# A change to a kernel

A Trainium2 kernel in raw Bass. Each change is traced through the code before it is run; then its result is given, and at the end why.

## The inputs

The reference program's inputs, by name, type and shape:

~~~text
x: float32 [12500, 64]
src: int32 [212500]
dst: int32 [212500]
edge_attr_32: float32 [212500, 32]
edge_type_200: int32 [212500]
L0_gnn_r: float32 [200, 64]
L0_gnn_W: float32 [64, 64]
L1_gnn_W1: float32 [64, 160]
L1_gnn_b1: float32 [64]
L1_gnn_W2: float32 [64, 64]
L1_gnn_b2: float32 [64]
L1_gnn_w_ih: float32 [192, 64]
L1_gnn_w_hh: float32 [192, 64]
L1_gnn_b_ih: float32 [192]
L1_gnn_b_hh: float32 [192]
L2_gnn_W1: float32 [64, 128]
L2_gnn_b1: float32 [128]
L2_gnn_W2: float32 [128, 64]
L2_gnn_b2: float32 [64]
L2_gnn_eps: float32 [1]
L3_gnn_W_l: float32 [64, 64]
L3_gnn_b_l: float32 [64]
L3_gnn_W_r: float32 [64, 64]
~~~

## The kernel

This version passes the check below. Parts that the changes do not touch are left out, as marked.

~~~python
from contextlib import ExitStack
import concourse.bass as bass
from concourse import mybir
ALU = mybir.AluOpType
ACT = mybir.ActivationFunctionType
AX_X = mybir.AxisListType.X
F32 = mybir.dt.float32
BF16 = mybir.dt.bfloat16
I32 = mybir.dt.int32
P = 128
N_NODES = 12500
N_EDGES = 212500
F = 64
EDGE_F = 32
HID = 128
J = 104
NP = J * P
JG = 4
GN = JG * P
GROUPS = J // JG
CHUNKS = 4
JC = J // CHUNKS
# ... lines 23 to 28 left out
EP = TILES * P
# ... lines 30 to 33 left out
EPS = 1e-5
# ... lines 35 to 38 left out
assert GROUPS % 2 == 0 and J % CHUNKS == 0 and PAD_NODE + P <= NP <= PACK * P and HALF <= P
def need(eng, sem, value):
    if not (isinstance(value, int) and value <= 0):
        eng.wait_ge(sem, value)
def first_then_loop(eng, n):
# ... lines 44 to 50 stand in the diff
            return c.enter_context(nc.sbuf_tensor(name, shape, dt))
        def psum(c, name, shape, dt=F32):
            return c.enter_context(nc.psum_tensor(name, shape, dt))
        def lasting_sem(name):
            return ctx.enter_context(nc.semaphore(name))
        stage_sems = []
        def sem(name):
            stage_sems.append(nc.alloc_semaphore(name=name))
            return stage_sems[-1]
# ... lines 60 to 66 left out
        h2_tab = nc.dram_tensor("h2_tab", [NP, F], F32).ap()
# ... lines 68 to 72 left out
        x_nm = sb(ctx, "x_nm", [P, J, F])
        h_nm = sb(ctx, "h_nm", [P, J, F])
        acc_t = sb(ctx, "acc_t", [P, NP])
# ... lines 76 to 81 left out
        rcnt = sb(ctx, "rcnt", [P, J])
# ... lines 83 to 86 left out
        ident = sb(ctx, "ident", [P, P])
        identb = sb(ctx, "identb", [P, P], BF16)
        iotab = sb(ctx, "iotab", [P, P], BF16)
        pidx = sb(ctx, "pidx", [P, 1])
        spare_row = sb(ctx, "spare_row", [P, 1])
        earlier = sb(ctx, "earlier", [P, P])
        zero_t = sb(ctx, "zero_t", [P, P])
# ... lines 94 to 102 stand in the diff
        b22_sb = sb(ctx, "b22_sb", [P, F])
        eps1 = sb(ctx, "eps1", [P, 1])
        wl3_sb = sb(ctx, "wl3_sb", [F, F])
        wr3_sb = sb(ctx, "wr3_sb", [F + 1, F])
        passed = lasting_sem("passed")
        def hold(eng, semaphore, value):
            if not (isinstance(value, int) and value <= 0):
                eng.wait_ge(semaphore, value)
                eng.sem_inc(passed, 1)
        slot_done = [[lasting_sem(f"slot_done{b}_{k}") for k in range(K)] for b in range(2)]
# ... lines 113 to 168 stand in the diff
        with ExitStack() as ph:
            norm = Norm(ph, 0, dinv)
            cols_i = sb(ph, "cols_i", [P, 2, TILES], I32)
            hi_b = sb(ph, "hi_b", [P, TILES], BF16)
            one_lo = sb(ph, "one_lo", [P, 2, P, K], BF16)
            one_hi = sb(ph, "one_hi", [P, 2, J, K], BF16)
            iota_k = sb(ph, "iota_k", [P, P, K], BF16)
# ... lines 176 to 182 stand in the diff
            rows = sb(ph, "rows", [1, 5, SUPERS])
            deg = sb(ph, "deg", [P, 3, J])
# ... lines 185 to 190 stand in the diff
            ranges_ready, ranges_turned, range_cols, ranges_spread = (
                sem("ranges_ready"), sem("ranges_turned"), sem("range_cols"), sem("ranges_spread"))
# ... lines 193 to 198 stand in the diff
                    sp.dma_start(cols_i[:, 0, :], src_cols).then_inc(ids_in, 16)
                    sp.dma_start(cols_i[:, 1, :], dst_cols).then_inc(ids_in, 16)
                    sp.dma_start(x_nm[:, :, :], by_node(x_in)).then_inc(x_loaded, 16)
                    sp.wait_ge(zeros_ready, 1)
                    for k in range(PARTS):
                        sp.dma_start(parts[k].rearrange("(p j) f -> p (j f)", p=P),
                                     acc_t[:, 0:(J + 1) * F]).then_inc(zeroed, 16)
# ... lines 206 to 208 left out
                def _(pool):
                    pool.iota(iota_i[:, :], [[1, P]], base=0, channel_multiplier=0).then_inc(iotas, 1)
                    pool.iota(pidx_i[:, :], [[1, 1]], base=0, channel_multiplier=1).then_inc(iotas, 1)
                    pool.memset(zero_b[:, :], 0.0).then_inc(zero_ready, 1)
                    pool.memset(zero_t[:, :], 0.0).then_inc(zero_ready, 1)
# ... lines 214 to 232 stand in the diff
                    def step(ins):
                        nonlocal n
                        n += 1
                        ins.then_inc(prep, 1)
# ... lines 237 to 242 left out
                    step(dve.tensor_copy(iota_k[:, :, :], iotab[:, :, None].to_broadcast([P, P, K])))
                    step(dve.tensor_scalar(ident[:, :], iotab[:, :], pidx[:, 0:1], None, ALU.is_equal))
                    step(dve.tensor_scalar(identb[:, :], iotab[:, :], pidx[:, 0:1], None, ALU.is_equal))
                    step(dve.tensor_scalar(earlier[:, :], iotab[:, :], pidx[:, 0:1], None, ALU.is_lt))
# ... lines 247 to 255 stand in the diff
                    step(dve.tensor_copy(dstf[:, 0:TILES], cols_i[:, 1, :]))
                    settled()
# ... lines 258 to 268 left out
                    dve.tensor_reduce(range_p[:, 0, :], by_step, AX_X, ALU.min).then_inc(ranges_ready, 1)
                    dve.tensor_reduce(range_p[:, 1, :], by_step, AX_X, ALU.max).then_inc(ranges_ready, 1)
# ... lines 271 to 331 left out
                def _(pe):
# ... lines 333 to 340 left out
                    pe.matmul(ps_deg[:, 0:J], identb[:, :], zero_b[:, 0:J], start=True, stop=False,
                              skip_group_check=True)
                    for i in first_then_loop(pe, HALF):
                        for b in range(2):
# ... lines 345 to 347 left out
                            for k in range(K):
                                last = pe.matmul(ps_deg[:, 0:J], one_lo[:, b, :, k], one_hi[:, b, :, k], start=False,
                                                 stop=False, skip_group_check=True)
                            last.then_inc(counted, 1)
                    pe.wait_ge(range_cols, 1)
                    for c in range(2):
                        for row, column in enumerate((0, 2, 3)):
                            last = pe.matmul(ps_b[:, row, c * P:c * P + HALF],
# ... lines 356 to 361 stand in the diff
        def window_parts(i, b, eng, table=meta):
            return window_parts_of(2 * i + b, eng, table)
        def before(eng, s):
            return eng.value_load(cumx[0:1, bass.ds(s, 1)], min_val=0, max_val=SUPERS * P)
        def further(eng, base, w):
            return nc.s_assert_within(base + (w + 1) * P, 0, BASE_MAX, skip_runtime_bounds_check_because=
                                      "windows end with the one that holds the greatest destination")
        end_stage()
        with ExitStack() as ph:
# ... lines 371 to 375 left out
            same = sb(ph, "same", [P, 2, K, P])
# ... lines 377 to 386 left out
            win_in = [sem(f"l0_win_in{b}") for b in range(2)]
            win_x, rel_f, rel_ready, dst_spread, src_spread = (
                sem(f"l0_{n}") for n in ("win_x", "rel_f", "rel_ready", "dst_spread", "src_spread"))
            hot_ready, same_ready, dup_ready, ndup_ready, small, at_ready = (
                sem(f"l0_{n}") for n in ("hot_ready", "same_ready", "dup_ready", "ndup_ready", "small", "at_ready"))
# ... lines 392 to 395 left out
            with nc.Block() as block:
# ... lines 397 to 469 left out
                def _(pe):
# ... lines 471 to 493 left out
                    for i in first_then_loop(pe, HALF):
                        for b in range(2):
# ... lines 496 to 521 left out
                            pe.matmul(ps_msg[:, b, K - 1, :], zero_t[:, :], u_win[:, b, :], start=False, stop=True,
                                      skip_group_check=True).then_inc(msg_done, 1)
# ... lines 524 to 560 left out
        with ExitStack() as ph:
# ... lines 562 to 570 left out
            HJ = J // 2
# ... lines 572 to 577 left out
                def _(sp):
                    for c in range(2):
                        for k in range(PARTS):
                            sp.dma_start(sums[k][:, c * HJ:(c + 1) * HJ, :],
                                         by_node(parts[k])[:, c * HJ:(c + 1) * HJ, :]).then_inc(part_in[k][c], 16)
                @block.gpsimd
                def _(pool):
                    for c in range(2):
                        for k in (2, 3):
                            pool.wait_ge(part_in[k][c], 16)
                        cc = slice(c * HJ, (c + 1) * HJ)
                        pool.tensor_tensor(sums[2][:, cc, :], sums[2][:, cc, :], sums[3][:, cc, :],
                                           ALU.add).then_inc(pairs_added, 1)
# ... lines 591 to 638 left out
                def _(act):
                    for i in first_then_loop(act, GROUPS // 2):
                        for b in range(2):
                            g = 2 * i + b
                            act.wait_ge(agg_turned, g + 1)
                            need(act, out_ready, g - 1)
                            nc.scalar.activation(agg_t[:, b, :, :], ps_at[:, b, 0:2, :], ACT.Copy).then_inc(agg_t_ready, 1)
            c3.close()
            norm = Norm(ph, 1, smalls_before=5 * CHUNKS)
            h_st = sb(ph, "h_st", [P, 2, JG, F])
            h_t = sb(ph, "h_t", [P, 2, 2, P])
            ab = sb(ph, "ab", [P, 2, 2, JG, F])
            ps_ht = psum(ph, "ps_ht", [P, 2, 4, P])
            ps_ab = psum(ph, "ps_ab", [P, 2, 2, 4 * F])
            staged, turned, turned_copied, ab_done, ab_copied = (
                sem(f"n1_{n}") for n in ("staged", "turned", "turned_copied", "ab_done", "ab_copied"))
# ... lines 655 to 668 left out
                def _(pool):
                    pool.wait_ge(normed, 2 * CHUNKS)
                    for i in first_then_loop(pool, GROUPS // 2):
                        for b in range(2):
                            g = 2 * i + b
                            hold(pool, turned, g - 1)
                            pool.tensor_copy(h_st[:, b, :, :], h_nm[:, bass.ds(g * JG, JG), :]).then_inc(staged, 1)
# ... lines 676 to 693 left out
                def _(act):
                    norm.activation(act)
                    for i in first_then_loop(act, GROUPS // 2):
                        for b in range(2):
                            g = 2 * i + b
                            act.wait_ge(turned, g + 1)
                            need(act, ab_done, g - 1)
                            nc.scalar.activation(h_t[:, b, :, :], ps_ht[:, b, 0:2, :], ACT.Copy).then_inc(turned_copied, 1)
# ... lines 702 to 730 left out
        with ExitStack() as ph:
# ... lines 732 to 749 left out
            iota_set, cleared, ones_ready, win_x, rel_f, rel_ready, dst_spread, hot_t_ready, hot_ready = (
# ... lines 751 to 754 left out
            pre_main, pre_done, pre_added, act_ready, seg_main, acc_done = (
                sem(f"l1_{n}") for n in ("pre_main", "pre_done", "pre_added", "act_ready", "seg_main", "acc_done"))
            with nc.Block() as block:
                @block.sync
                def _(sp):
                    for i in first_then_loop(sp, TURNS):
                        for r in range(RING):
# ... lines 762 to 767 left out
                            sp.dma_start(edge[:, r, :], edge_t[:, bass.ds(s * ST, ST)]).then_inc(edge_in[r], 16)
                            sp.dma_start(b_win[:, r, :], b_tab[bass.ds(base, P), :]).then_inc(win_in[r], 16)
                            with sp.If(more > 0):
                                seen = before(sp, s)
                                with sp.Fori(0, more) as w:
                                    hold(sp, pre_main, s + 1)
                                    hold(sp, prex_done, seen + w + 1)
                                    sp.dma_start(b_win[:, r, :],
                                                 b_tab[bass.ds(further(sp, base, w), P), :]).then_inc(win_x, 16)
                                    hold(sp, win_x, (seen + w + 1) * 16)
                @block.gpsimd
                def _(pool):
                    gather_rows(pool, idx, idx_in, a_tab, a_rows, landed, pre_added)
                @block.vector
                def _(dve):
                    def one_hots(b, offsets):
# ... lines 784 to 793 stand in the diff
                        dve.tensor_scalar(rel[:, b, :], dstf[:, bass.ds(s * K, K)], base_all[:, bass.ds(s, 1)], -1.0,
                                          ALU.subtract, ALU.max).then_inc(rel_f, 1)
                        dve.wait_ge(rel_f, s + 1)
                        dve.tensor_scalar(relb[:, b, :], rel[:, b, :], float(P), None, ALU.min).then_inc(rel_ready, 1)
                    def accumulate(b, s, base):
                        cols = acc_t[0:F + 1, bass.ds(base, P)]
                        need(dve, acc_done, s)
                        dve.wait_ge(seg_main, s + 1)
                        dve.tensor_tensor(cols, cols, ps_seg[0:F + 1, b, 0, :], ALU.add).then_inc(acc_done, 1)
# ... lines 803 to 865 left out
                def _(pe):
# ... lines 867 to 894 left out
                    for i in first_then_loop(pe, TURNS):
                        for r in range(RING):
# ... lines 897 to 932 left out
                            pe.matmul(ps_pre[:, b, K - 1, :], zero_t[:, :], b_win[:, r, :], start=False, stop=True,
                                      skip_group_check=True).then_inc(pre_done, 1)
# ... lines 935 to 938 left out
                def _(act):
                    act.wait_ge(ones_ready, 1)
                    for i in first_then_loop(act, TURNS):
                        for r in range(RING):
                            s = RING * i + r
                            b = r % 2
                            hold(act, pre_added, s + 1)
# ... lines 946 to 970 stand in the diff
                    sp.dma_start(cnt_tab.rearrange("(a j) p -> a (j p)", a=1), acc_t[F:F + 1, :]).then_inc(cnt_out, 16)
# ... lines 972 to 1085 stand in the diff
                rows_of = sb(ph, f"h_rows{layer}", [P, RING, K, F])
                rel = sb(ph, f"rel{layer}", [P, K])
                hot = sb(ph, f"hot{layer}", [P, 2, K, P])
                ps_seg = psum(ph, f"ps_seg{layer}", [P, 2, 4, P])
                ps_iota = psum(ph, f"ps_iota{layer}", [P, 4, P])
                idx_in = [sem(f"l{layer}_idx_in{r}") for r in range(RING)]
                landed = [sem(f"l{layer}_landed{r}") for r in range(RING)]
                cleared, iota_set, rel_ready, hot_ready, seg_main, seg_done, acc_done, segx_hot, segx_done = (
                    sem(f"l{layer}_{n}") for n in ("cleared", "iota_set", "rel_ready", "hot_ready", "seg_main",
                                                   "seg_done", "acc_done", "segx_hot", "segx_done"))
                with nc.Block() as block:
                    @block.sync
                    def _(sp):
                        load_indices(sp, idx, idx_in, landed)
                    @block.gpsimd
                    def _(pool):
                        gather_rows(pool, idx, idx_in, table, rows_of, landed, seg_done)
                    @block.vector
                    def _(dve):
# ... lines 1105 to 1108 left out
                        dve.memset(acc_t[0:F, :], 0.0).then_inc(cleared, 1)
                        dve.wait_ge(iota_set, 1)
                        dve.wait_ge(cleared, 1)
                        for i in first_then_loop(dve, TURNS):
                            for r in range(RING):
# ... lines 1114 to 1122 left out
                                cols = acc_t[0:F, bass.ds(base, P)]
# ... lines 1124 to 1165 left out
        with ExitStack() as ph:
            c6 = ExitStack()
            h_st = sb(c6, "h_st6", [P, 2, JG, F])
# ... lines 1169 to 1174 left out
            staged, turned, z_ready, hid_done, hid_ready, out_ready, upd_ready, x_done = (
                sem(f"n3_{n}") for n in ("staged", "turned", "z_ready", "hid_done", "hid_ready", "out_ready",
                                         "upd_ready", "x_done"))
            with nc.Block() as block:
                @block.gpsimd
                def _(pool):
                    for i in first_then_loop(pool, GROUPS // 2):
                        for b in range(2):
                            g = 2 * i + b
                            hold(pool, turned, g - 1)
                            pool.tensor_copy(h_st[:, b, :, :], h_nm[:, bass.ds(g * JG, JG), :]).then_inc(staged, 1)
                @block.tensor
                def _(pe):
                    def turn(b, g):
                        pe.wait_ge(staged, g + 1)
                        hold(pe, z_ready, g - 1)
                        for q in range(JG):
                            last = pe.transpose(ps_h[:, b, q * P:(q + 1) * P], h_st[:, b, q, :], ident[:, :])
                        last.then_inc(turned, 1)
# ... lines 1194 to 1220 left out
                def _(dve):
                    def finish(b, g):
                        cols = bass.ds(g * JG, JG)
                        dve.wait_ge(out_ready, g + 1)
                        dve.tensor_tensor(upd[:, b, :, :], ps_out[:, b, 0:JG, :],
                                          b22_sb[:, None, :].to_broadcast([P, JG, F]), ALU.add).then_inc(upd_ready, 1)
                        dve.wait_ge(upd_ready, g + 1)
                        dve.tensor_tensor(x_nm[:, cols, :], x_nm[:, cols, :], upd[:, b, :, :], ALU.add).then_inc(x_done, 1)
# ... lines 1229 to 1241 left out
            norm = Norm(ph, 3, smalls_before=13 * CHUNKS)
            with nc.Block() as block:
                @block.vector
                def _(dve):
                    norm.vector(dve)
                @block.scalar
                def _(act):
                    norm.activation(act)
                @block.sync
                def _(sp):
                    norm.store(sp, h3_tab, 2)
# ... lines 1253 to 1255 left out
        with ExitStack() as ph:
            h_st = sb(ph, "h_st7", [P, 2, JG, F])
            acc_st = sb(ph, "acc_st", [F, 2, GN])
            h_t = sb(ph, "h_t7", [F + 1, 2, GN])
# ... lines 1260 to 1263 left out
            ones_set, staged, acc_staged, turned, h_t_ready, l_done, r_done, meaned, summed, x_done, stored = (
                sem(f"n4_{n}") for n in ("ones_set", "staged", "acc_staged", "turned", "h_t_ready", "l_done", "r_done",
                                         "meaned", "summed", "x_done", "stored"))
            with nc.Block() as block:
# ... lines 1268 to 1300 left out
                def _(act):
                    for i in first_then_loop(act, GROUPS // 2):
                        for b in range(2):
                            g = 2 * i + b
                            act.wait_ge(turned, g + 1)
                            need(act, r_done, g - 1)
                            nc.scalar.activation(h_t[0:F, b, :], ps_h[:, b, :], ACT.Copy).then_inc(h_t_ready, 1)
                @block.vector
                def _(dve):
                    dve.memset(h_t[F:F + 1, :, :], 1.0).then_inc(ones_set, 1)
                    for i in first_then_loop(dve, GROUPS // 2):
                        for b in range(2):
                            g = 2 * i + b
                            cols = bass.ds(g * JG, JG)
# ... lines 1315 to 1320 left out
                            dve.tensor_tensor(lin[:, b, :, :], lin[:, b, :, :], ps_r[:, b, 0:JG, :],
                                              ALU.add).then_inc(summed, 1)
                            dve.wait_ge(summed, g + 1)
                            dve.scalar_tensor_tensor(out=x_nm[:, cols, :], in0=lin[:, b, :, :], scalar=0.0,
                                                     in1=x_nm[:, cols, :], op0=ALU.max, op1=ALU.add).then_inc(x_done, 1)
                @block.sync
                def _(sp):
                    for c in range(2):
                        cc = slice(c * (J // 2), (c + 1) * (J // 2))
                        sp.wait_ge(x_done, (c + 1) * GROUPS // 2)
                        sp.dma_start(by_node(out)[:, cc, :], x_nm[:, cc, :]).then_inc(stored, 16)
                    sp.wait_ge(stored, 32)
def _laid_out(v, np):
    def f32(shape):
        return np.zeros(shape, np.float32)
# ... lines 1336 to 1342 left out
    edge_t = f32((EDGE_F + 1, EP))
    edge_t[:EDGE_F, :N_EDGES] = v["edge_attr_32"].T
    edge_t[EDGE_F] = 1.0
    def twice(w):
        a = f32((2 * F, 2 * F))
        a[:F, :F] = w
# ... lines 1349 to 1358 stand in the diff
        "src_cols": ids["src"].T,
        "dst_cols": ids["dst"].T,
        "edge_t": edge_t,
# ... lines 1362 to 1371 stand in the diff
        "b22": v["L2_gnn_b2"][None],
        "eps_in": v["L2_gnn_eps"][None],
        "wl3": v["L3_gnn_W_l"].T,
        "wr3b": np.concatenate([v["L3_gnn_W_r"].T, v["L3_gnn_b_l"][None]], 0),
    }
def kernel(**inputs):
    import numpy as np
# ... lines 1379 to 1389 left out
~~~

## The check

Each version is built for the chip and then run in the instruction-level simulator with its race detector on. The run must end, and the outputs must be finite and agree with the reference within bounds. A version can fail by a data race, a semaphore race, a deadlock, NaN or inf, wrong values, a read of memory that it has not written, or a refusal by the build. The simulator fills memory that was never written with NaN and refuses most reads of bytes that still belong to an earlier tile.

## Change 1, to the kernel above

~~~diff
--- before.py
+++ after.py
@@ -44,7 +44,7 @@
     yield 0
     with eng.Fori(1, n) as i:
         yield i
-def gnn_kernel(nc, x_in, src_steps, src_cols, dst_cols, edge_t, w0bd, w1ab, w1c, w2b, wgate, bih, bhh,
+def gnn_kernel(nc, x_in, src_steps, src_cols, dst_cols, edge_t, w0bd, w1ab, w1c, w2x, wihx, whx,
                w21, b21, w22, b22, eps_in, wl3, wr3b, out):
     with ExitStack() as ctx:
         def sb(c, name, shape, dt=F32):
@@ -94,9 +94,8 @@
         w0_sb = sb(ctx, "w0_sb", [P, P])
         w1ab_sb = sb(ctx, "w1ab_sb", [P, 2 * P])
         w1c_sb = sb(ctx, "w1c_sb", [EDGE_F + 1, F])
-        w2_sb = sb(ctx, "w2_sb", [F + 1, F])
-        wg_sb = sb(ctx, "wg_sb", [P, 4 * F])
-        bg_sb = sb(ctx, "bg_sb", [P, 4 * F])
+        whx_sb = sb(ctx, "whx_sb", [P, 3 * F])
+        wc_sb = sb(ctx, "wc_sb", [F + 2, 4 * F])
         w21_sb = sb(ctx, "w21_sb", [F, HID])
         b21_sb = sb(ctx, "b21_sb", [HID, 1])
         w22_sb = sb(ctx, "w22_sb", [HID, F])
@@ -113,56 +112,58 @@
         (centered, squared, var_ready, rooted, normed, table_stored, ln_small) = (
             lasting_sem(n) for n in ("centered", "squared", "var_ready", "rooted", "normed", "table_stored", "ln_small"))
         class Norm:
-            def __init__(self, c, turn, scale=None, smalls_before=0):
+            def __init__(self, c, turn, scale=None, smalls_before=0, bounds=None):
                 self.sq = sb(c, f"sq_{turn}", [P, J, F])
                 self.st = sb(c, f"st_{turn}", [P, 5, J])
                 self.scale = scale
                 self.chunks_before = turn * CHUNKS
-                self.smalls_before = smalls_before
+                self.smalls = smalls_before
+                bounds = bounds or [c * JC for c in range(CHUNKS + 1)]
+                self.chunks = [slice(bounds[c], bounds[c + 1]) for c in range(CHUNKS)]
+            def small(self, dve, ins):
+                ins.then_inc(ln_small, 1)
+                self.smalls += 1
+                dve.wait_ge(ln_small, self.smalls)
+            def center(self, dve, c):
+                st, cc = self.st, self.chunks[c]
+                width = cc.stop - cc.start
+                self.small(dve, dve.tensor_reduce(st[:, 0, cc], x_nm[:, cc, :], AX_X, ALU.add))
+                self.small(dve, dve.tensor_scalar(st[:, 1, cc], st[:, 0, cc], -1.0 / F, None, ALU.mult))
+                dve.tensor_tensor(h_nm[:, cc, :], x_nm[:, cc, :], st[:, 1, cc, None].to_broadcast([P, width, F]),
+                                  ALU.add).then_inc(centered, 1)
+            def variance(self, dve, c):
+                st, cc = self.st, self.chunks[c]
+                dve.wait_ge(squared, self.chunks_before + c + 1)
+                self.small(dve, dve.tensor_reduce(st[:, 2, cc], self.sq[:, cc, :], AX_X, ALU.add))
+                dve.tensor_scalar(st[:, 3, cc], st[:, 2, cc], 1.0 / F, EPS, ALU.mult, ALU.add).then_inc(var_ready, 1)
+            def rescale(self, dve, c):
+                st, cc = self.st, self.chunks[c]
+                width = cc.stop - cc.start
+                dve.wait_ge(rooted, self.chunks_before + c + 1)
+                self.small(dve, dve.reciprocal(st[:, 1, cc], st[:, 4, cc]))
+                if self.scale is not None:
+                    self.small(dve, dve.tensor_tensor(st[:, 1, cc], st[:, 1, cc], self.scale[:, cc], ALU.mult))
+                dve.scalar_tensor_tensor(out=h_nm[:, cc, :], in0=h_nm[:, cc, :], scalar=0.0,
+                                         in1=st[:, 1, cc, None].to_broadcast([P, width, F]), op0=ALU.max,
+                                         op1=ALU.mult).then_inc(normed, 1)
             def vector(self, dve):
-                st, before, n = self.st, self.chunks_before, self.smalls_before
-                parts_of = [slice(c * JC, (c + 1) * JC) for c in range(CHUNKS)]
-                for c, cc in enumerate(parts_of):
-                    dve.tensor_reduce(st[:, 0, cc], x_nm[:, cc, :], AX_X, ALU.add).then_inc(ln_small, 1)
-                    n += 1
-                    dve.wait_ge(ln_small, n)
-                    dve.tensor_scalar(st[:, 1, cc], st[:, 0, cc], -1.0 / F, None, ALU.mult).then_inc(ln_small, 1)
-                    n += 1
-                    dve.wait_ge(ln_small, n)
-                    dve.tensor_tensor(h_nm[:, cc, :], x_nm[:, cc, :], st[:, 1, cc, None].to_broadcast([P, JC, F]),
-                                      ALU.add).then_inc(centered, 1)
-                for c, cc in enumerate(parts_of):
-                    dve.wait_ge(squared, before + c + 1)
-                    dve.tensor_reduce(st[:, 2, cc], self.sq[:, cc, :], AX_X, ALU.add).then_inc(ln_small, 1)
-                    n += 1
-                    dve.wait_ge(ln_small, n)
-                    dve.tensor_scalar(st[:, 3, cc], st[:, 2, cc], 1.0 / F, EPS, ALU.mult,
-                                      ALU.add).then_inc(var_ready, 1)
-                for c, cc in enumerate(parts_of):
-                    dve.wait_ge(rooted, before + c + 1)
-                    dve.reciprocal(st[:, 1, cc], st[:, 4, cc]).then_inc(ln_small, 1)
-                    n += 1
-                    dve.wait_ge(ln_small, n)
-                    if self.scale is not None:
-                        dve.tensor_tensor(st[:, 1, cc], st[:, 1, cc], self.scale[:, cc], ALU.mult).then_inc(ln_small, 1)
-                        n += 1
-                        dve.wait_ge(ln_small, n)
-                    dve.scalar_tensor_tensor(out=h_nm[:, cc, :], in0=h_nm[:, cc, :], scalar=0.0,
-                                             in1=st[:, 1, cc, None].to_broadcast([P, JC, F]), op0=ALU.max,
-                                             op1=ALU.mult).then_inc(normed, 1)
+                for part in (self.center, self.variance, self.rescale):
+                    for c in range(CHUNKS):
+                        part(dve, c)
+            def square(self, act, c):
+                cc = self.chunks[c]
+                act.wait_ge(centered, self.chunks_before + c + 1)
+                nc.scalar.activation(self.sq[:, cc, :], h_nm[:, cc, :], ACT.Square).then_inc(squared, 1)
+            def root(self, act, c):
+                cc = self.chunks[c]
+                act.wait_ge(var_ready, self.chunks_before + c + 1)
+                nc.scalar.activation(self.st[:, 4, cc], self.st[:, 3, cc], ACT.Sqrt).then_inc(rooted, 1)
             def activation(self, act):
-                before = self.chunks_before
-                for c in range(CHUNKS):
-                    cc = slice(c * JC, (c + 1) * JC)
-                    act.wait_ge(centered, before + c + 1)
-                    nc.scalar.activation(self.sq[:, cc, :], h_nm[:, cc, :], ACT.Square).then_inc(squared, 1)
-                for c in range(CHUNKS):
-                    cc = slice(c * JC, (c + 1) * JC)
-                    act.wait_ge(var_ready, before + c + 1)
-                    nc.scalar.activation(self.st[:, 4, cc], self.st[:, 3, cc], ACT.Sqrt).then_inc(rooted, 1)
+                for part in (self.square, self.root):
+                    for c in range(CHUNKS):
+                        part(act, c)
             def store(self, sp, table, stored_before):
-                for c in range(CHUNKS):
-                    cc = slice(c * JC, (c + 1) * JC)
+                for c, cc in enumerate(self.chunks):
                     sp.wait_ge(normed, self.chunks_before + c + 1)
                     sp.dma_start(by_node(table)[:, cc, :], h_nm[:, cc, :]).then_inc(table_stored, 16)
                 sp.wait_ge(table_stored, 16 * CHUNKS * (stored_before + 1))
@@ -176,7 +177,8 @@
             iota_i = sb(ph, "iota_i", [P, P], I32)
             pidx_i = sb(ph, "pidx_i", [P, 1], I32)
             zero_b = sb(ph, "zero_b", [P, J], BF16)
-            bias_i = sb(ph, "bias_i", [P, 3 * F])
+            w2x_sb = sb(ph, "w2x_sb", [F + 2, F + 2])
+            wihx_sb = sb(ph, "wihx_sb", [F + 2, 4 * F])
             range_p = sb(ph, "range_p", [P, 2, SUPERS])
             range_c = sb(ph, "range_c", [HALF, 2, 4])
             more_i = sb(ph, "more_i", [HALF, 2, 2], I32)
@@ -185,6 +187,7 @@
             ps_deg = psum(ph, "ps_deg", [P, 512])
             ps_t = psum(ph, "ps_t", [P, 4, P])
             ps_b = psum(ph, "ps_b", [P, 3, 2 * P])
+            ps_wc = psum(ph, "ps_wc", [P, 512])
             ids_in, x_loaded, w_loaded, biases_in = sem("ids_in"), sem("x_loaded"), sem("w_loaded"), sem("biases_in")
             iotas, zeros_ready, zeroed, idents = sem("iotas"), sem("zeros_ready"), sem("zeroed"), sem("idents")
             prep = sem("prep")
@@ -193,6 +196,7 @@
             los, his, counted = sem("los"), sem("his"), sem("counted")
             zero_ready, codes_ready, deg_ready, deg_rooted = (
                 sem("zero_ready"), sem("codes_ready"), sem("deg_ready"), sem("deg_rooted"))
+            b2_negated, gate_folded, gate_kept = sem("b2_negated"), sem("gate_folded"), sem("gate_kept")
             with nc.Block() as block:
                 @block.sync
                 def _(sp):
@@ -214,19 +218,20 @@
                     pool.memset(acc_t[:, 0:(J + 1) * F], 0.0).then_inc(zeros_ready, 1)
                 @block.scalar
                 def _(act):
-                    loads = ((w0_sb, w0bd), (w1ab_sb, w1ab), (w1c_sb, w1c), (w2_sb, w2b), (wg_sb, wgate),
+                    loads = ((w0_sb, w0bd), (w1ab_sb, w1ab), (w1c_sb, w1c), (w2x_sb, w2x), (wihx_sb, wihx), (whx_sb, whx),
                              (w21_sb, w21), (b21_sb, b21), (w22_sb, w22), (wl3_sb, wl3), (wr3_sb, wr3b))
                     for tile, source in loads:
                         act.dma_start(tile[:, :], source).then_inc(w_loaded, 16)
                     act.dma_start(b22_sb[:, :], b22.to_broadcast([P, F])).then_inc(w_loaded, 16)
-                    act.dma_start(bias_i[:, :], bih.to_broadcast([P, 3 * F])).then_inc(biases_in, 16)
-                    act.dma_start(bg_sb[:, 0:2 * F], bhh[:, 0:2 * F].to_broadcast([P, 2 * F])).then_inc(biases_in, 16)
-                    act.dma_start(bg_sb[:, 3 * F:4 * F], bhh[:, 2 * F:3 * F].to_broadcast([P, F])).then_inc(biases_in, 16)
                     act.dma_start(eps1[:, :], eps_in.to_broadcast([P, 1])).then_inc(biases_in, 16)
                     act.wait_ge(w_loaded, 16 * (len(loads) + 1))
+                    nc.scalar.activation(w2x_sb[0:F, F + 1:F + 2], w2x_sb[0:F, F:F + 1], ACT.Copy,
+                                         scale=-1.0).then_inc(b2_negated, 1)
                     act.wait_ge(deg_ready, 1)
                     nc.scalar.activation(deg[:, 2, :], deg[:, 0, :], ACT.Sqrt).then_inc(deg_rooted, 1)
                     norm.activation(act)
+                    act.wait_ge(gate_folded, 1)
+                    nc.scalar.activation(wc_sb[:, :], ps_wc[0:F + 2, 0:4 * F], ACT.Copy).then_inc(gate_kept, 1)
                 @block.vector
                 def _(dve):
                     n = 0
@@ -247,9 +252,7 @@
                     step(dve.tensor_scalar(spare_row[:, :], pidx[:, :], float(NP), None, ALU.add))
                     settled()
                     dve.sem_inc(idents, 1)
-                    dve.wait_ge(biases_in, 64)
-                    step(dve.tensor_tensor(bg_sb[:, 0:2 * F], bg_sb[:, 0:2 * F], bias_i[:, 0:2 * F], ALU.add))
-                    step(dve.tensor_copy(bg_sb[:, 2 * F:3 * F], bias_i[:, 2 * F:3 * F]))
+                    dve.wait_ge(biases_in, 16)
                     step(dve.tensor_scalar(eps1[:, :], eps1[:, :], 1.0, None, ALU.add))
                     dve.wait_ge(ids_in, 32)
                     step(dve.tensor_copy(srcf[:, :], cols_i[:, 0, :]))
@@ -356,6 +359,9 @@
                                              range_c[:, c, column:column + 1].to_broadcast([HALF, P]),
                                              ident[0:HALF, 0:HALF], start=True, stop=True)
                     last.then_inc(ranges_spread, 1)
+                    pe.wait_ge(b2_negated, 1)
+                    pe.matmul(ps_wc[0:F + 2, 0:4 * F], w2x_sb[:, :], wihx_sb[:, :], start=True,
+                              stop=True).then_inc(gate_folded, 1)
         def window_parts_of(s, eng, table=meta):
             word = eng.value_load(table[0:1, bass.ds(s, 1)], min_val=0, max_val=BASE_MAX * PACK + PACK - 1)
             return word // PACK, word % PACK
@@ -784,10 +790,11 @@
                         return dve.tensor_tensor(hot[:, b, :, :], ps_iota[:, 0:1, :].to_broadcast([P, K, P]),
                                                  offsets[:, :, None].to_broadcast([P, K, P]), ALU.is_equal)
                     dve.tensor_copy(ps_iota[:, 0, :], iotab[:, :]).then_inc(iota_set, 1)
-                    dve.memset(acc_t[:, :], 0.0).then_inc(cleared, 1)
+                    dve.memset(acc_t[0:F, :], 0.0).then_inc(cleared, 1)
+                    dve.memset(acc_t[F:F + 2, :], 1.0).then_inc(cleared, 1)
                     dve.memset(act_rows[:, :, :, :], 1.0).then_inc(ones_ready, 1)
                     dve.wait_ge(iota_set, 1)
-                    dve.wait_ge(cleared, 1)
+                    dve.wait_ge(cleared, 2)
                     def relate(b, s):
                         need(dve, dst_spread, s - 1)
                         need(dve, hot_ready, s - 1)
@@ -946,25 +953,25 @@
                             nc.scalar.activation(act_rows[:, b, :, 0:F], pre[:, b, :, :], ACT.Relu).then_inc(act_ready, 1)
         end_stage()
         with ExitStack() as ph:
-            c5 = ExitStack()
-            h_st = sb(c5, "h_st5", [P, 2, JG, F])
-            acc_st = sb(c5, "acc_st5", [F + 1, 2, GN])
-            ha_t = sb(c5, "ha_t", [P, 2, GN])
-            gates = sb(c5, "gates", [P, 2, JG, 4 * F])
-            rz = sb(c5, "rz", [P, 2, JG, 2 * F])
-            cand = sb(c5, "cand", [P, 2, JG, F])
-            new = sb(c5, "new", [P, 2, JG, F])
-            mix = sb(c5, "mix", [P, 2, JG, F])
-            cnt_j = sb(c5, "cnt_j", [J, P])
-            cnt_n = sb(c5, "cnt_n", [P, J])
-            ps_ha = psum(c5, "ps_ha", [P, 2, GN])
-            ps_g = psum(c5, "ps_g", [P, 2, JG, 4 * F])
-            ps_c = psum(c5, "ps_c", [P, 512])
+            GBUF = 3
+            HBUF = 2
+            CNT_AT = GROUPS // 2
+            ends = (8, 15, 21, GROUPS)
+            norm = Norm(ph, 2, smalls_before=9 * CHUNKS, bounds=[0] + [e * JG for e in ends])
+            h_t = sb(ph, "h_t5", [P, HBUF, 2, P])
+            rz = sb(ph, "rz", [P, GBUF, JG, 2 * F])
+            cand = sb(ph, "cand", [P, GBUF, JG, F])
+            new = sb(ph, "new", [P, GBUF, JG, F])
+            mix = sb(ph, "mix", [P, GBUF, JG, F])
+            cnt_j = sb(ph, "cnt_j", [J, P])
+            cnt_n = sb(ph, "cnt_n", [P, J])
+            ps_g = psum(ph, "ps_g", [P, GBUF, JG, 4 * F])
+            ps_ht = psum(ph, "ps_ht5", [P, HBUF, 4, P])
             cnt_out, cnt_back, cnt_turned, cnt_copied, cnt_max = (
                 sem(f"n2_{n}") for n in ("cnt_out", "cnt_back", "cnt_turned", "cnt_copied", "cnt_max"))
-            acc_staged, staged, ha_done, ha_copied, g_done, g_biased, rz_ready, rh, pre_n, n_ready, d1, d2, d3, x_done = (
-                sem(f"n2_{n}") for n in ("acc_staged", "staged", "ha_done", "ha_copied", "g_done", "g_biased", "rz_ready", "rh",
-                                         "pre_n", "n_ready", "d1", "d2", "d3", "x_done"))
+            h_turned, h_t_ready, g_done, rz_ready, rh, pre_n, n_ready, d1, d2, d3, x_done = (
+                sem(f"n2_{n}") for n in ("h_turned", "h_t_ready", "g_done", "rz_ready", "rh", "pre_n", "n_ready", "d1",
+                                         "d2", "d3", "x_done"))
             with nc.Block() as block:
                 @block.sync
                 def _(sp):
@@ -972,114 +979,123 @@
                     sp.wait_ge(cnt_out, 16)
                     sp.dma_start(cnt_j[:, :], cnt_tab).then_inc(cnt_back, 16)
                     sp.wait_ge(cnt_back, 16)
+                    norm.store(sp, h2_tab, 1)
+                @block.tensor
+                def _(pe):
+                    def turn(g):
+                        if g >= HBUF:
+                            pe.wait_ge(h_t_ready, g - HBUF + 1)
+                        for q in range(2):
+                            j = g * JG + 2 * q
+                            last = pe.transpose(ps_ht[:, g % HBUF, q, :],
+                                                h_nm[:, j:j + 2, :].rearrange("p a f -> p (a f)"), ident[:, :])
+                        last.then_inc(h_turned, 1)
+                    turn(0)
+                    for g in range(GROUPS):
+                        if g + 1 < GROUPS:
+                            turn(g + 1)
+                        pe.wait_ge(h_t_ready, g + 1)
+                        if g >= GBUF:
+                            pe.wait_ge(pre_n, g - GBUF + 1)
+                        for q in range(JG):
+                            j = g * JG + q
+                            side = slice((q % 2) * F, (q % 2 + 1) * F)
+                            pe.matmul(ps_g[:, g % GBUF, q, :], acc_t[0:F + 2, j * P:(j + 1) * P], wc_sb[:, :],
+                                      start=True, stop=False, skip_group_check=True)
+                            last = pe.matmul(ps_g[:, g % GBUF, q, 0:3 * F], h_t[side, g % HBUF, q // 2, :],
+                                             whx_sb[side, :], start=False, stop=True, skip_group_check=True)
+                        last.then_inc(g_done, 1)
+                        if g == CNT_AT:
+                            pe.wait_ge(cnt_back, 16)
+                            pe.transpose(ps_ht[:, 0, 2, 0:J], cnt_j[:, :], ident[0:J, 0:J]).then_inc(cnt_turned, 1)
+                @block.scalar
+                def _(act):
+                    def keep_turned(g):
+                        act.wait_ge(h_turned, g + 1)
+                        if g >= HBUF:
+                            act.wait_ge(g_done, g - HBUF + 1)
+                        nc.scalar.activation(h_t[:, g % HBUF, :, :], ps_ht[:, g % HBUF, 0:2, :],
+                                             ACT.Copy).then_inc(h_t_ready, 1)
+                    def tanh(g):
+                        act.wait_ge(pre_n, g + 1)
+                        if g >= GBUF:
+                            act.wait_ge(d3, g - GBUF + 1)
+                        nc.scalar.activation(new[:, g % GBUF, :, :], cand[:, g % GBUF, :, :],
+                                             ACT.Tanh).then_inc(n_ready, 1)
+                    keep_turned(0)
+                    keep_turned(1)
+                    for g in range(GROUPS):
+                        act.wait_ge(g_done, g + 1)
+                        if g >= GBUF:
+                            act.wait_ge(d2, g - GBUF + 1)
+                        nc.scalar.activation(rz[:, g % GBUF, :, :], ps_g[:, g % GBUF, :, 0:2 * F],
+                                             ACT.Sigmoid).then_inc(rz_ready, 1)
+                        if g + 2 < GROUPS:
+                            keep_turned(g + 2)
+                        if g >= 1:
+                            tanh(g - 1)
+                        if g == CNT_AT + 1:
+                            act.wait_ge(cnt_turned, 1)
+                            nc.scalar.activation(cnt_n[:, :], ps_ht[:, 0, 2, 0:J], ACT.Copy).then_inc(cnt_copied, 1)
+                        for c, end in enumerate(ends[:-1]):
+                            if g == end + 3:
+                                norm.square(act, c)
+                            if g == end + 4:
+                                norm.root(act, c)
+                    tanh(GROUPS - 1)
+                    norm.square(act, CHUNKS - 1)
+                    norm.root(act, CHUNKS - 1)
                 @block.gpsimd
                 def _(pool):
-                    def blend(b, g):
-                        cols = bass.ds(g * JG, JG)
+                    for g in range(GROUPS):
+                        cols = slice(g * JG, (g + 1) * JG)
+                        b = g % GBUF
                         pool.wait_ge(n_ready, g + 1)
-                        need(pool, x_done, g - 1)
-                        pool.tensor_tensor(mix[:, b, :, :], h_st[:, b, :, :], new[:, b, :, :], ALU.subtract).then_inc(d1, 1)
+                        if g >= GBUF:
+                            pool.wait_ge(x_done, g - GBUF + 1)
+                        pool.tensor_tensor(mix[:, b, :, :], h_nm[:, cols, :], new[:, b, :, :], ALU.subtract).then_inc(d1, 1)
                         pool.wait_ge(d1, g + 1)
                         pool.tensor_tensor(mix[:, b, :, :], mix[:, b, :, :], rz[:, b, :, F:2 * F], ALU.mult).then_inc(d2, 1)
-                    for i in first_then_loop(pool, GROUPS // 2):
-                        for b in range(2):
-                            g = 2 * i + b
-                            hold(pool, ha_done, g - 1)
-                            hold(pool, d1, g - 1)
-                            pool.tensor_copy(h_st[:, b, :, :], h_nm[:, bass.ds(g * JG, JG), :]).then_inc(staged, 1)
-                            if not (isinstance(g, int) and g == 0):
-                                blend(1 - b, g - 1)
-                    blend(1, GROUPS - 1)
-                @block.tensor
-                def _(pe):
-                    pe.wait_ge(cnt_back, 16)
-                    pe.transpose(ps_c[:, 0:J], cnt_j[:, :], ident[0:J, 0:J]).then_inc(cnt_turned, 1)
-                    def gate_sums(b, g):
-                        pe.wait_ge(ha_copied, g + 1)
-                        need(pe, g_biased, g - 1)
-                        for q in range(JG):
-                            last = pe.matmul(ps_g[:, b, q, :], ha_t[:, b, q * P:(q + 1) * P], wg_sb[:, :],
-                                             start=True, stop=True)
-                        last.then_inc(g_done, 1)
-                    for i in first_then_loop(pe, GROUPS // 2):
-                        for b in range(2):
-                            g = 2 * i + b
-                            pe.wait_ge(staged, g + 1)
-                            hold(pe, ha_copied, g - 1)
-                            for q in range(JG):
-                                pe.transpose(ps_ha[0:F, b, q * P:(q + 1) * P], h_st[:, b, q, :], ident[:, :])
-                            pe.wait_ge(acc_staged, g + 1)
-                            pe.matmul(ps_ha[F:2 * F, b, :], w2_sb[:, :], acc_st[:, b, :],
-                                      start=True, stop=True).then_inc(ha_done, 1)
-                            if not (isinstance(g, int) and g == 0):
-                                gate_sums(1 - b, g - 1)
-                    gate_sums(1, GROUPS - 1)
-                @block.scalar
-                def _(act):
-                    def gate_functions(b, g):
-                        act.wait_ge(g_biased, g + 1)
-                        need(act, d2, g - 1)
-                        nc.scalar.activation(rz[:, b, :, :], gates[:, b, :, 0:2 * F], ACT.Sigmoid).then_inc(rz_ready, 1)
-                        act.wait_ge(pre_n, g + 1)
-                        need(act, d3, g - 1)
-                        nc.scalar.activation(new[:, b, :, :], cand[:, b, :, :], ACT.Tanh).then_inc(n_ready, 1)
-                    act.wait_ge(cnt_turned, 1)
-                    nc.scalar.activation(cnt_n[:, :], ps_c[:, 0:J], ACT.Copy).then_inc(cnt_copied, 1)
-                    for i in first_then_loop(act, GROUPS // 2):
-                        for b in range(2):
-                            g = 2 * i + b
-                            hold(act, ha_done, g - 1)
-                            nc.scalar.activation(acc_st[:, b, :], acc_t[0:F + 1, bass.ds(g * GN, GN)],
-                                                 ACT.Copy).then_inc(acc_staged, 1)
-                            act.wait_ge(ha_done, g + 1)
-                            need(act, g_done, g - 1)
-                            nc.scalar.activation(ha_t[:, b, :], ps_ha[:, b, :], ACT.Copy).then_inc(ha_copied, 1)
-                            if not (isinstance(g, int) and g == 0):
-                                gate_functions(1 - b, g - 1)
-                    gate_functions(1, GROUPS - 1)
+                        pool.wait_ge(d2, g + 1)
+                        pool.tensor_tensor(mix[:, b, :, :], mix[:, b, :, :], new[:, b, :, :], ALU.add).then_inc(d3, 1)
                 @block.vector
                 def _(dve):
-                    dve.wait_ge(cnt_copied, 1)
-                    dve.tensor_scalar(rcnt[:, :], cnt_n[:, :], 1.0, None, ALU.max).then_inc(cnt_max, 1)
-                    dve.wait_ge(cnt_max, 1)
-                    dve.reciprocal(rcnt[:, :], rcnt[:, :]).then_inc(cnt_max, 1)
-                    def finish(b, g):
-                        cols = bass.ds(g * JG, JG)
-                        dve.wait_ge(d2, g + 1)
-                        dve.tensor_tensor(mix[:, b, :, :], mix[:, b, :, :], new[:, b, :, :], ALU.add).then_inc(d3, 1)
+                    def update(g):
+                        cols = slice(g * JG, (g + 1) * JG)
                         dve.wait_ge(d3, g + 1)
-                        dve.tensor_tensor(x_nm[:, cols, :], x_nm[:, cols, :], mix[:, b, :, :], ALU.add).then_inc(x_done, 1)
-                    for i in first_then_loop(dve, GROUPS // 2):
-                        for b in range(2):
-                            g = 2 * i + b
-                            dve.wait_ge(g_done, g + 1)
-                            need(dve, pre_n, g - 1)
-                            need(dve, rz_ready, g - 1)
-                            dve.tensor_tensor(gates[:, b, :, :], ps_g[:, b, :, :],
-                                              bg_sb[:, None, :].to_broadcast([P, JG, 4 * F]), ALU.add).then_inc(g_biased, 1)
-                            if not (isinstance(g, int) and g == 0):
-                                finish(1 - b, g - 1)
-                            dve.wait_ge(rz_ready, g + 1)
-                            need(dve, n_ready, g - 1)
-                            dve.tensor_tensor(cand[:, b, :, :], rz[:, b, :, 0:F], gates[:, b, :, 3 * F:4 * F],
-                                              ALU.mult).then_inc(rh, 1)
-                            dve.wait_ge(rh, g + 1)
-                            dve.tensor_tensor(cand[:, b, :, :], cand[:, b, :, :], gates[:, b, :, 2 * F:3 * F],
-                                              ALU.add).then_inc(pre_n, 1)
-                    finish(1, GROUPS - 1)
+                        dve.tensor_tensor(x_nm[:, cols, :], x_nm[:, cols, :], mix[:, g % GBUF, :, :],
+                                          ALU.add).then_inc(x_done, 1)
+                    for g in range(GROUPS):
+                        b = g % GBUF
+                        dve.wait_ge(rz_ready, g + 1)
+                        if g >= GBUF:
+                            dve.wait_ge(n_ready, g - GBUF + 1)
+                        dve.tensor_tensor(cand[:, b, :, :], rz[:, b, :, 0:F], ps_g[:, b, :, 2 * F:3 * F],
+                                          ALU.mult).then_inc(rh, 1)
+                        dve.wait_ge(rh, g + 1)
+                        dve.tensor_tensor(cand[:, b, :, :], cand[:, b, :, :], ps_g[:, b, :, 3 * F:4 * F],
+                                          ALU.add).then_inc(pre_n, 1)
+                        if g >= 2:
+                            update(g - 2)
+                        if g == CNT_AT + 3:
+                            dve.wait_ge(cnt_copied, 1)
+                            dve.tensor_scalar(rcnt[:, :], cnt_n[:, :], -1.0, 1.0, ALU.add, ALU.max).then_inc(cnt_max, 1)
+                            dve.wait_ge(cnt_max, 1)
+                            dve.reciprocal(rcnt[:, :], rcnt[:, :]).then_inc(cnt_max, 1)
+                        for c, end in enumerate(ends[:-1]):
+                            if g == end + 2:
+                                dve.wait_ge(x_done, end)
+                                norm.center(dve, c)
+                            if g == end + 4:
+                                norm.variance(dve, c)
+                            if g == end + 5:
+                                norm.rescale(dve, c)
+                    update(GROUPS - 2)
+                    update(GROUPS - 1)
                     dve.wait_ge(x_done, GROUPS)
-            c5.close()
-            norm = Norm(ph, 2, smalls_before=9 * CHUNKS)
-            with nc.Block() as block:
-                @block.vector
-                def _(dve):
-                    norm.vector(dve)
-                @block.scalar
-                def _(act):
-                    norm.activation(act)
-                @block.sync
-                def _(sp):
-                    norm.store(sp, h2_tab, 1)
+                    norm.center(dve, CHUNKS - 1)
+                    norm.variance(dve, CHUNKS - 1)
+                    norm.rescale(dve, CHUNKS - 1)
         def edge_sums(layer, table):
             with ExitStack() as ph:
                 idx = sb(ph, f"idx{layer}", [P, RING, K], I32)
@@ -1349,10 +1365,16 @@
         a[F:, F:] = w
         return a
     w1, wih, whh = v["L1_gnn_W1"], v["L1_gnn_w_ih"], v["L1_gnn_w_hh"]
-    gate = f32((2 * F, 4 * F))
-    gate[:F, :2 * F] = whh[:2 * F].T
-    gate[:F, 3 * F:] = whh[2 * F:].T
-    gate[F:, :3 * F] = wih.T
+    w2x = f32((F + 2, F + 2))
+    w2x[:F, :F] = v["L1_gnn_W2"]
+    w2x[:F, F] = v["L1_gnn_b2"]
+    w2x[F:, F + 1] = 1.0
+    wihx = f32((F + 2, 4 * F))
+    wihx[:F, :2 * F] = wih[:2 * F].T
+    wihx[:F, 3 * F:] = wih[2 * F:].T
+    wihx[F, :2 * F] = v["L1_gnn_b_ih"][:2 * F]
+    wihx[F, 3 * F:] = v["L1_gnn_b_ih"][2 * F:]
+    wihx[F + 1, :3 * F] = v["L1_gnn_b_hh"]
     return {
         "x_in": x,
         "src_steps": ids["src"].reshape(SUPERS, K, P).transpose(0, 2, 1),
@@ -1362,10 +1384,9 @@
         "w0bd": twice(v["L0_gnn_W"]),
         "w1ab": np.concatenate([twice(w1[:, :F].T), twice(w1[:, F:2 * F].T)], 1),
         "w1c": np.concatenate([w1[:, 2 * F:].T, v["L1_gnn_b1"][None]], 0),
-        "w2b": np.concatenate([v["L1_gnn_W2"].T, v["L1_gnn_b2"][None]], 0),
-        "wgate": gate,
-        "bih": v["L1_gnn_b_ih"][None],
-        "bhh": v["L1_gnn_b_hh"][None],
+        "w2x": w2x,
+        "wihx": wihx,
+        "whx": np.concatenate([whh.T, whh.T], 0),
         "w21": v["L2_gnn_W1"],
         "b21": v["L2_gnn_b1"][:, None],
         "w22": v["L2_gnn_W2"],
~~~

### Trace

**Step 1. Hunks in order.**
- Signature: `w2b, wgate, bih, bhh` become `w2x, wihx, whx`.
- Lasting tiles: `whx_sb [P,192]` and `wc_sb [66,256]` replace `w2_sb`, `wg_sb` and `bg_sb`.
- `Norm`: split into `center`, `variance`, `rescale`, `square` and `root`, with `bounds`. Semaphores `ln_small`, `centered`, `squared`, `var_ready`, `rooted` and `normed` stay.
- First stage: `w2x_sb`, `wihx_sb`, PSUM `ps_wc [P,512]`, semaphores `b2_negated`, `gate_folded`, `gate_kept`. Eleven table loads; `biases_in` now reaches 16. One PE matmul and two ACT copies are added.
- Layer 1 vector: `acc_t[0:F]` is zeroed and `acc_t[F:F+2]` set to 1; `cleared` reaches 2.
- Gate stage: rewritten with unrolled Python loops, `GBUF=3`, `HBUF=2`, `ends=(8, 15, 21, GROUPS)`, `ps_g`, `ps_ht`, and the norm interleaved.
- Host: `w2x`, `wihx` and `whx` built.

**Step 2. The fold.** With `w2x_sb` stationary, `ps_wc[m,n]` is the sum over k of `w2x[k,m]*wihx[k,n]`.
- Rows 0..63 give the product of W2 and w_ih.
- Row 64 gives b2 through w_ih.
- Row 65 gives minus that, plus both biases.

Row F of `acc_t` begins at 1, so it ends at count+1; row 65 stays 1. The extra b2 term cancels. `cnt_n` has 1 subtracted by `-1.0, 1.0, ALU.add, ALU.max`, which restores max(count,1). The hidden part of the candidate moved to columns 2F:3F and the input part to 3F:4F. `cand` multiplies r by 2F:3F and adds 3F:4F. The arithmetic agrees.

**Step 3. Who writes the new first-stage operands?** ACT waits `16 * (len(loads) + 1)` = 192, which is 11 loads plus `b22`. It then negates b2 and raises `b2_negated`. PE waits for that before reading `w2x_sb` and `wihx_sb`, so both loads are ordered before the matmul. ACT copies `ps_wc` after `gate_folded`. DVE's `biases_in` wait of 16 matches the one remaining DMA. `ps_b` is 3 KiB per partition, so whether `ps_wc` starts in a fresh bank depends on allocator rounding that is not printed; this stays open as a possible bank conflict only.

**Step 4. `acc_t` initialisation.** The second memset starts at partition 64, covers two rows and raises `cleared`; the wait is now 2. `accumulate` adds only rows 0..64, so row 65 is still 1 when the gate matmul reads `acc_t[0:F + 2, ...]`.

**Step 5. Gate-stage PSUM.** `ps_g` takes 3·4·256·4 = 12288 bytes, six banks. `ps_ht` takes two. All eight are used. Each `q` opens with `start=True` over 256 columns, then adds over 192. Two `q` share a bank, but `q=0` is complete before `q=1` opens, so the bit clearing harms nothing. Buffer reuse at g=3 waits `pre_n >= 1`; DVE's last `ps_g` read of group 0 is the one that raises it, and it follows ACT's sigmoid through `rz_ready`. That reuse is ordered.

**Step 6. The count transpose in `ps_ht[:, 0, 2, 0:J]`.** `CNT_AT` is 13. PE at g=13 issues `turn(14)` into buffer 0, waits `h_t_ready >= 14` (group 13's copy) and `pre_n >= 11`, does its matmuls, then transposes counts into buffer 0, the same bank. ACT's `keep_turned(14)` reads slots 0:2 of that bank and is released by `h_turned >= 15`. Does PE wait for it? `h_t_ready >= 15` would prove it, and that is waited for at g=14, later. So a PE write and an ACT read in one bank × quadrant are unordered, though their bytes differ. The Trainium skill's PSUM page says such accesses collide if simultaneous, even at other addresses. Whether they overlap depends on timing. Similarly `turn(18)` waits only `h_t_ready >= 17`, which `keep_turned(16)` raises before ACT's count copy in the same trip. This is a possible bank conflict.

**Step 7. Ring waits on Pool, ACT and DVE.** At g=3 Pool waits `x_done >= 1` before reusing `mix`; DVE's `update(0)` ran in its trip 2, so this can be met. ACT's sigmoid at g=3 waits `d2 >= 1`; `tanh(0)` came in ACT trip 1, so Pool can have done it. `tanh(3)` waits `d3 >= 1`. `cand` at g=3 waits `n_ready >= 1`. No cycle appears in the first trips, and a middle trip has the same distances. At g=14 ACT waits `cnt_turned` from PE trip 13, and at g=16 DVE waits `cnt_copied` from ACT trip 14.

**Step 8. The interleaved norm.** `GROUPS = J // JG` = 104 // 4 = 26, so g runs 0..25. Chunk bounds are 0, 32, 60, 84, 104. The loops take `ends[:-1]` = 8, 15, 21.
- End 8: DVE centers at g=10, ACT squares at 11, DVE variance at 12, ACT root at 12, DVE rescale at 13.
- End 15: center 17, square 18, variance 19, root 19, rescale 20.
- End 21: center 23, square 24, variance 25, root 25, rescale at `g == end + 5` = 26.

Is g=26 ever reached? `for g in range(GROUPS)` stops at 25. Does the tail make up for it? After the loop DVE runs `update(GROUPS - 2)`, `update(GROUPS - 1)`, then `norm.center`, `norm.variance` and `norm.rescale`, each with `CHUNKS - 1` = 3. None is called with chunk 2. The rescale of chunk 2 is never emitted.

**Step 9. Following the missing rescale.** `normed` is raised only in `rescale`. Turn 2 has `chunks_before` = 8. Chunks 0, 1 and 3 raise it to 9, 10 and 11. SP runs `norm.store(sp, h2_tab, 1)`, which waits `normed` at 9, 10, 11 and 12. The third wait is met by chunk 3's rescale, so chunk 2 would be stored merely centered. The fourth, `sp.wait_ge(normed, self.chunks_before + c + 1)` with c=3, asks for 12 while the final value in this block is 11. The other engines finish; SP never does, and later stages lie behind this block. DVE's own wait `rooted >= 12` for chunk 3 is met, since ACT roots all four chunks, so only SP is stuck.

**Step 10. Weighing.** The lost chunk-2 rescale stops SP on every schedule, before any wrong output can be compared. The shared `ps_ht` bank (step 6) and the unprinted placement of `ps_wc` are possible conflicts. The forecast is a hang in the gate stage, at the last `normed` wait; a bank-conflict report ahead of it is the main alternative.

Verdict before the run: it deadlocks (chance of passing: 3 in 100).

### Result

The version failed with a data race.

~~~text
PsumBankConflict: PSUM bank conflict (core 0): PE WRITE(ps_g) and the earlier PE WRITE(ps_g) both use PSUM bank 0, partitions 0-31, and nothing orders them: the earlier instruction is PE instruction #17314 and engine PE is only synchronized with PE instructions through #17310. PSUM collision: two Tensor Engine matmuls from different row tiles (stationary operands at SBUF partitions 0 and 64, tiling mode 64x128) write the same PSUM bank quadrant (partitions 0-127 and 0-127) without ordering. The PE array runs different row tiles of one tiling mode concurrently; on trn2 this is NRT error 1004 (PSUM_COLLISION) at 4 or more fp32 columns per matmul and silently wrong sums at 1-2 columns.
Prior Instruction I-6125 :  PE Matmult out=[dt.float32@ps_g_set:[[3072, 128], [1, 192]]] in=[dt.float32@whx_sb_set:[[192, 64], [1, 192]], dt.float32@h_t5_set:[[512, 64], [1, 128]]] start_tensor_calc=False stop_tensor_calc=True tile_size=(64, 128) tile_position=(0, 0) 
Current Instruction I-6127 :  PE Matmult out=[dt.float32@ps_g_set+256:[[3072, 128], [1, 192]]] in=[dt.float32@whx_sb_set+12288:[[192, 64], [1, 192]], dt.float32@h_t5_set+32768:[[512, 64], [1, 128]]] start_tensor_calc=False stop_tensor_calc=True tile_size=(64, 128) tile_position=(64, 0) 
~~~

## Trying a fix

The message names two hidden-part matmuls in ps_g bank 0. Prior I-6125 is q=0, on rows 0-63; current I-6127, at +256, is q=1, on rows 64-127. The change's `side` alternates row tiles, while two 256-column slots share a bank. The full-row matmul between them is not a wait: PE is synchronized only through #17310, and the earlier write is #17314. Pair q=2, q=3 repeats it. Each odd q must wait for the even q's completion; a semaphore keeps the layout and adds no SBUF. Two faults found by the trace are mended too: step 6's shared ps_ht bank, with waits before the count transpose and before turn(18), and step 8's absent rescale of chunk 2, added after the loop.

~~~diff
--- before.py
+++ after.py
@@ -970,4 +970,5 @@
             cnt_out, cnt_back, cnt_turned, cnt_copied, cnt_max = (
                 sem(f"n2_{n}") for n in ("cnt_out", "cnt_back", "cnt_turned", "cnt_copied", "cnt_max"))
+            side_done = sem("n2_side_done")
             h_turned, h_t_ready, g_done, rz_ready, rh, pre_n, n_ready, d1, d2, d3, x_done = (
                 sem(f"n2_{n}") for n in ("h_turned", "h_t_ready", "g_done", "rz_ready", "rh", "pre_n", "n_ready", "d1",
@@ -1001,12 +1002,19 @@
                             j = g * JG + q
                             side = slice((q % 2) * F, (q % 2 + 1) * F)
+                            if q % 2 == 1:
+                                pe.wait_ge(side_done, 2 * g + q // 2 + 1)
                             pe.matmul(ps_g[:, g % GBUF, q, :], acc_t[0:F + 2, j * P:(j + 1) * P], wc_sb[:, :],
                                       start=True, stop=False, skip_group_check=True)
                             last = pe.matmul(ps_g[:, g % GBUF, q, 0:3 * F], h_t[side, g % HBUF, q // 2, :],
                                              whx_sb[side, :], start=False, stop=True, skip_group_check=True)
+                            if q % 2 == 0:
+                                last.then_inc(side_done, 1)
                         last.then_inc(g_done, 1)
                         if g == CNT_AT:
                             pe.wait_ge(cnt_back, 16)
+                            pe.wait_ge(h_t_ready, g + 2)
                             pe.transpose(ps_ht[:, 0, 2, 0:J], cnt_j[:, :], ident[0:J, 0:J]).then_inc(cnt_turned, 1)
+                        if g == CNT_AT + 3:
+                            pe.wait_ge(cnt_copied, 1)
                 @block.scalar
                 def _(act):
@@ -1091,4 +1099,5 @@
                             if g == end + 5:
                                 norm.rescale(dve, c)
+                    norm.rescale(dve, CHUNKS - 2)
                     update(GROUPS - 2)
                     update(GROUPS - 1)
~~~

The even matmuls raise side_done twice per group, and each odd q waits for exactly its partner's count, so both bank pairs are ordered. The h_t_ready and cnt_copied waits need only work issued earlier, and rescale of chunk 2 brings normed to 12 and the ln_small total to 52. One more semaphore is needed. A further fault in the rewritten gate stage, hidden so far, is the main risk; a pass is likely. Chance of passing: 82 in 100.

The patched version passed the check.

The pass shows the patched version ends with no race reported; it was not run on a chip. It cures the fault: each odd `q` now starts after its even partner has completed. That wait stands before the odd `acc_t` matmul, so it also holds back that full-row matmul, though the message names only the hidden pair. Any overlap of the two row tiles inside such a pair is given up; an odd `q` and the even `q` after it write different banks and have no such wait. The step 6 waits and the chunk 2 rescale were not tested alone.

## Why change 1 failed

The rule is in the message and on the Trainium skill's PSUM page: different row tiles may not write one bank at once, and software must order them; disjoint columns do not help. Before the change each gate matmul contracted over all 128 partitions of `ha_t` and `wg_sb`, so there were no row tiles. Whether the pair overlaps in time on a chip is not run.

The trace in hindsight. Step 5 went wrong: "Two `q` share a bank, but `q=0` is complete before `q=1` opens". It took issue order on PE as completion and weighed only the clearing of bits. The printed `side` slice, beside the 1 KiB `q` stride, showed two row tiles in one bank.

Steps 8 and 9 hold in arithmetic, but that hang was not run; the race came first. The patched version ran to its end with the missing rescale added after the loop.

Step 6's suspected bank overlap was not reported by a run either. In the patched version the wait for `h_t_ready` at 15 covers `keep_turned(14)` before the count transpose, and the wait for `cnt_copied` covers ACT's count copy before `turn(18)`.

To carry over. When a change slices matmul operands to part of the partitions, work out each matmul's row tile from its start partition and size, and check whether matmuls of different row tiles of one tiling mode write the same PSUM bank and 32-partition quadrant with no wait between them.
